# Cheaper step boundaries, branch-flag loads without bounds checks, and later waits for the layer norms' reciprocals

A Trainium2 kernel in raw Bass, reviewed for correctness before it was run.

## The reference

~~~python
import numpy as np
import jax
import jax.numpy as jnp
def _softmax(x, axis=-1):
    return jax.nn.softmax(x, axis=axis)
def _gelu(x):
    return jax.nn.gelu(x, approximate=True)
def _silu(x):
    return jax.nn.silu(x)
def _sigmoid(x):
    return jax.nn.sigmoid(x)
def _layernorm(x, axis=-1, eps=1e-05):
    m = jnp.mean(x, axis=axis, keepdims=True)
    v = jnp.var(x, axis=axis, keepdims=True)
    return (x - m) / jnp.sqrt(v + eps)
def _scatter_add(tgt, idx, src, axis=0):
    return tgt.at[idx].add(src)
def _segment_sum(src, seg, n):
    return jax.ops.segment_sum(src, seg, n)
kernel_name = 'mk_gnn_ffn_d2_gnn_r16_f87fe8'
def setup_inputs(seed: int=0):
    np.random.seed(seed)
    _w = jnp.asarray
    def _rec_inputs():
        import jax
        import jax.numpy as jnp
        _gk = jax.random.key(seed)
        x = -0.0003713 + 1 * jax.random.normal(jax.random.fold_in(_gk, 1), (3125, 256), jnp.float32)
        src = jax.random.randint(jax.random.fold_in(_gk, 2), (50000,), 0, 3125, jnp.int32)
        dst = jnp.minimum((3125 * jax.random.uniform(jax.random.fold_in(_gk, 3), (50000,)) ** 2.0).astype(jnp.int32), 49999)
        _o = jnp.argsort(dst, stable=True)
        src = src[_o]
        dst = dst[_o]
        edge_attr_64 = -5.3897e-05 + 0.999841 * jax.random.normal(jax.random.fold_in(_gk, 12), (50000, 64), jnp.float32)
        return (x, src, dst, edge_attr_64)
    x, src, dst, edge_attr_64 = _rec_inputs()
    def _L0_gnn_setup():
        import jax, jax.numpy as jnp
        import numpy as np
        N_NODES = 3125
        N_EDGES = 25000
        D_NODE = 256
        D_EDGE = 64
        LN_EPS = 1e-06
        def _layer_norm(x, scale, bias):
            mu = jnp.mean(x, axis=-1, keepdims=True)
            var = jnp.mean(jnp.square(x - mu), axis=-1, keepdims=True)
            return (x - mu) * jax.lax.rsqrt(var + LN_EPS) * scale + bias
        def _glorot(key, shape):
            fan_in, fan_out = shape
            std = jnp.sqrt(2.0 / (fan_in + fan_out))
            return std * jax.random.normal(key, shape, dtype=jnp.float32)
        def _relu_mlp_skip(x, Ws, bs):
            n = len(Ws)
            for i, (W, b) in enumerate(zip(Ws, bs)):
                y = x @ W + b
                if i < n - 1:
                    y = jax.nn.relu(y)
                x = x + y if y.shape[-1] == x.shape[-1] else y
            return x
        key = jax.random.key(seed)
        ks = jax.random.split(key, 10)
        inp = {'nodes': jax.random.normal(ks[0], (N_NODES, D_NODE), dtype=jnp.float32), 'edges': jax.random.normal(ks[1], (N_EDGES, D_EDGE), dtype=jnp.float32), 'senders': jax.random.randint(ks[2], (N_EDGES,), 0, N_NODES, dtype=jnp.int32), 'receivers': jax.random.randint(ks[3], (N_EDGES,), 0, N_NODES, dtype=jnp.int32), 'W_message': _glorot(ks[4], (D_NODE + D_EDGE, D_NODE)), 'mlp_W0': _glorot(ks[5], (D_NODE, D_NODE)), 'mlp_b0': jnp.zeros((D_NODE,), jnp.float32), 'mlp_W1': _glorot(ks[6], (D_NODE, D_NODE)), 'mlp_b1': jnp.zeros((D_NODE,), jnp.float32), 'mlp_W2': _glorot(ks[7], (D_NODE, D_NODE)), 'mlp_b2': jnp.zeros((D_NODE,), jnp.float32), 'ln_aggr_scale': jnp.ones((D_NODE,), jnp.float32), 'ln_aggr_bias': jnp.zeros((D_NODE,), jnp.float32), 'ln_out_scale': jnp.ones((D_NODE,), jnp.float32), 'ln_out_bias': jnp.zeros((D_NODE,), jnp.float32)}
        return inp
    _L0_gnn_all = _L0_gnn_setup()
    _L0_gnn_in = {k: v for k, v in _L0_gnn_all.items() if k in ('W_message', 'mlp_W0', 'mlp_b0', 'mlp_W1', 'mlp_b1', 'mlp_W2', 'mlp_b2', 'ln_aggr_scale', 'ln_aggr_bias', 'ln_out_scale', 'ln_out_bias')}
    del _L0_gnn_all
    def _L0_ffn_setup():
        import jax, jax.numpy as jnp
        import numpy as np
        B, S, H, F, E, K = (8, 256, 256, 512, 16, 2)
        EPS = 1e-05
        key = jax.random.key(seed)
        ks = jax.random.split(key, 9)
        sc = 0.02
        return {'x': jax.random.normal(ks[0], (B, S, H), dtype=jnp.float32), 'gate_w': jax.random.normal(ks[1], (H, E), dtype=jnp.float32) * sc, 'gate_b': jnp.zeros((E,), dtype=jnp.float32), 'w1': jax.random.normal(ks[2], (E, H, F), dtype=jnp.float32) * sc, 'b1': jnp.zeros((E, F), dtype=jnp.float32), 'w2': jax.random.normal(ks[3], (E, F, H), dtype=jnp.float32) * sc, 'b2': jnp.zeros((E, H), dtype=jnp.float32), 'gamma': jnp.ones((H,), dtype=jnp.float32), 'beta': jnp.zeros((H,), dtype=jnp.float32)}
    _L0_ffn_all = _L0_ffn_setup()
    _L0_ffn_in = {k: v for k, v in _L0_ffn_all.items() if k in ('gate_w', 'gate_b', 'w1', 'b1', 'w2', 'b2', 'gamma', 'beta')}
    del _L0_ffn_all
    def _L1_gnn_setup():
        import jax, jax.numpy as jnp
        import numpy as np
        N = 6250
        E = 100000
        IN_FEATS = 256
        OUT_FEATS = 256
        MAXK = 32
        def _maxk(x, k):
            _, idx = jax.lax.top_k(x, k)
            rows = jnp.arange(x.shape[0])[:, None]
            mask = jnp.zeros_like(x).at[rows, idx].set(1.0)
            return x * mask
        key = jax.random.key(seed)
        k1, k2, k3, k4, k5 = jax.random.split(key, 5)
        feat = jax.random.normal(k1, (N, IN_FEATS), dtype=jnp.float32)
        W_self = jax.random.normal(k2, (IN_FEATS, OUT_FEATS), dtype=jnp.float32) * (1.0 / np.sqrt(IN_FEATS))
        W_neigh = jax.random.normal(k3, (IN_FEATS, OUT_FEATS), dtype=jnp.float32) * (1.0 / np.sqrt(IN_FEATS))
        src = jax.random.randint(k4, (E,), 0, N, dtype=jnp.int64)
        dst = jax.random.randint(k5, (E,), 0, N, dtype=jnp.int64)
        return {'feat': feat, 'W_self': W_self, 'W_neigh': W_neigh, 'src': src, 'dst': dst}
    _L1_gnn_all = _L1_gnn_setup()
    _L1_gnn_in = {k: v for k, v in _L1_gnn_all.items() if k in ('W_self', 'W_neigh')}
    del _L1_gnn_all
    def _L1_ffn_setup():
        import jax, jax.numpy as jnp
        import numpy as np
        NUM_EXPERTS = 8
        TOP_K = 2
        B, S, D = (8, 512, 256)
        def _moe(tokens, router_w, w1, b1, w2, b2):
            N = tokens.shape[0]
            E = router_w.shape[0]
            logits = tokens.astype(jnp.float32) @ router_w.astype(jnp.float32).T
            probs = jax.nn.softmax(logits, axis=-1)
            rw, re = jax.lax.top_k(probs, TOP_K)
            if TOP_K > 1:
                rw = rw / jnp.maximum(rw.sum(-1, keepdims=True), 1e-12)
            rw = rw.astype(tokens.dtype)
            combine = jnp.zeros((N, E), tokens.dtype).at[jnp.arange(N)[:, None], re].set(rw)
            out = tokens
            for e in range(E):
                h = jax.nn.gelu(tokens @ w1[e] + b1[e], approximate=False)
                y = h @ w2[e] + b2[e]
                out = out + combine[:, e:e + 1] * y
            return out
        key = jax.random.key(seed)
        ks = jax.random.split(key, 4)
        scale = 1.0 / np.sqrt(D).astype(np.float32)
        return {'input_embeddings': jax.random.normal(ks[0], (B, S, D), jnp.float32), 'router_w': jax.random.normal(ks[1], (NUM_EXPERTS, D), jnp.float32) * scale, 'w1': jax.random.normal(ks[2], (NUM_EXPERTS, D, D), jnp.float32) * scale, 'b1': jnp.zeros((NUM_EXPERTS, D), jnp.float32), 'w2': jax.random.normal(ks[3], (NUM_EXPERTS, D, D), jnp.float32) * scale, 'b2': jnp.zeros((NUM_EXPERTS, D), jnp.float32)}
    _L1_ffn_all = _L1_ffn_setup()
    _L1_ffn_in = {k: v for k, v in _L1_ffn_all.items() if k in ('router_w', 'w1', 'b1', 'w2', 'b2')}
    del _L1_ffn_all
    return {'x': x, 'src': src, 'dst': dst, 'edge_attr_64': edge_attr_64, 'L0_gnn_W_message': _L0_gnn_in['W_message'], 'L0_gnn_mlp_W0': _L0_gnn_in['mlp_W0'], 'L0_gnn_mlp_b0': _L0_gnn_in['mlp_b0'], 'L0_gnn_mlp_W1': _L0_gnn_in['mlp_W1'], 'L0_gnn_mlp_b1': _L0_gnn_in['mlp_b1'], 'L0_gnn_mlp_W2': _L0_gnn_in['mlp_W2'], 'L0_gnn_mlp_b2': _L0_gnn_in['mlp_b2'], 'L0_gnn_ln_aggr_scale': _L0_gnn_in['ln_aggr_scale'], 'L0_gnn_ln_aggr_bias': _L0_gnn_in['ln_aggr_bias'], 'L0_gnn_ln_out_scale': _L0_gnn_in['ln_out_scale'], 'L0_gnn_ln_out_bias': _L0_gnn_in['ln_out_bias'], 'L0_ffn_gate_w': _L0_ffn_in['gate_w'], 'L0_ffn_gate_b': _L0_ffn_in['gate_b'], 'L0_ffn_w1': _L0_ffn_in['w1'], 'L0_ffn_b1': _L0_ffn_in['b1'], 'L0_ffn_w2': _L0_ffn_in['w2'], 'L0_ffn_b2': _L0_ffn_in['b2'], 'L0_ffn_gamma': _L0_ffn_in['gamma'], 'L0_ffn_beta': _L0_ffn_in['beta'], 'L1_gnn_W_self': _L1_gnn_in['W_self'], 'L1_gnn_W_neigh': _L1_gnn_in['W_neigh'], 'L1_ffn_router_w': _L1_ffn_in['router_w'], 'L1_ffn_w1': _L1_ffn_in['w1'], 'L1_ffn_b1': _L1_ffn_in['b1'], 'L1_ffn_w2': _L1_ffn_in['w2'], 'L1_ffn_b2': _L1_ffn_in['b2']}
def reference(x, src, dst, edge_attr_64, L0_gnn_W_message, L0_gnn_mlp_W0, L0_gnn_mlp_b0, L0_gnn_mlp_W1, L0_gnn_mlp_b1, L0_gnn_mlp_W2, L0_gnn_mlp_b2, L0_gnn_ln_aggr_scale, L0_gnn_ln_aggr_bias, L0_gnn_ln_out_scale, L0_gnn_ln_out_bias, L0_ffn_gate_w, L0_ffn_gate_b, L0_ffn_w1, L0_ffn_b1, L0_ffn_w2, L0_ffn_b2, L0_ffn_gamma, L0_ffn_beta, L1_gnn_W_self, L1_gnn_W_neigh, L1_ffn_router_w, L1_ffn_w1, L1_ffn_b1, L1_ffn_w2, L1_ffn_b2):
    import jax
    import jax.numpy as jnp
    def _L0_gnn_ref(nodes, edges, senders, receivers, W_message, mlp_W0, mlp_b0, mlp_W1, mlp_b1, mlp_W2, mlp_b2, ln_aggr_scale, ln_aggr_bias, ln_out_scale, ln_out_bias):
        import jax, jax.numpy as jnp
        import numpy as np
        N_NODES = 3125
        N_EDGES = 25000
        D_NODE = 256
        D_EDGE = 64
        LN_EPS = 1e-06
        def _layer_norm(x, scale, bias):
            mu = jnp.mean(x, axis=-1, keepdims=True)
            var = jnp.mean(jnp.square(x - mu), axis=-1, keepdims=True)
            return (x - mu) * jax.lax.rsqrt(var + LN_EPS) * scale + bias
        def _glorot(key, shape):
            fan_in, fan_out = shape
            std = jnp.sqrt(2.0 / (fan_in + fan_out))
            return std * jax.random.normal(key, shape, dtype=jnp.float32)
        def _relu_mlp_skip(x, Ws, bs):
            n = len(Ws)
            for i, (W, b) in enumerate(zip(Ws, bs)):
                y = x @ W + b
                if i < n - 1:
                    y = jax.nn.relu(y)
                x = x + y if y.shape[-1] == x.shape[-1] else y
            return x
        total_nodes = nodes.shape[0]
        sender_features = nodes[senders]
        msg_in = jnp.concatenate([sender_features, edges], axis=-1)
        messages = msg_in @ W_message
        agg = jax.ops.segment_sum(messages, receivers, num_segments=total_nodes)
        h = _layer_norm(jax.nn.relu(agg) + nodes, ln_aggr_scale, ln_aggr_bias)
        nodes_out = _relu_mlp_skip(h, [mlp_W0, mlp_W1, mlp_W2], [mlp_b0, mlp_b1, mlp_b2])
        nodes_new = _layer_norm(nodes + nodes_out, ln_out_scale, ln_out_bias)
        return nodes_new
    def _L0_ffn_ref(x, gate_w, gate_b, w1, b1, w2, b2, gamma, beta):
        import jax, jax.numpy as jnp
        import numpy as np
        B, S, H, F, E, K = (8, 256, 256, 512, 16, 2)
        EPS = 1e-05
        gate_logits = x @ gate_w + gate_b
        topk_vals, topk_idx = jax.lax.top_k(gate_logits, K)
        topk_w = jax.nn.softmax(topk_vals, axis=-1)
        h = jax.nn.relu(jnp.einsum('bsh,ehf->bsef', x, w1) + b1)
        expert_out = jnp.einsum('bsef,efh->bseh', h, w2) + b2
        sel = jnp.take_along_axis(expert_out, topk_idx[:, :, :, None], axis=2)
        moe = jnp.sum(topk_w[..., None] * sel, axis=2)
        y = x + moe
        mu = jnp.mean(y, axis=-1, keepdims=True)
        var = jnp.var(y, axis=-1, keepdims=True)
        return (y - mu) / jnp.sqrt(var + EPS) * gamma + beta
    def _L1_gnn_ref(feat, W_self, W_neigh, src, dst):
        import jax, jax.numpy as jnp
        import numpy as np
        N = 6250
        E = 100000
        IN_FEATS = 256
        OUT_FEATS = 256
        MAXK = 32
        def _maxk(x, k):
            _, idx = jax.lax.top_k(x, k)
            rows = jnp.arange(x.shape[0])[:, None]
            mask = jnp.zeros_like(x).at[rows, idx].set(1.0)
            return x * mask
        n = feat.shape[0]
        h_self = feat @ W_self
        h_neigh = feat @ W_neigh
        h_sparse = _maxk(h_neigh, MAXK)
        msg = h_sparse[src]
        summed = jax.ops.segment_sum(msg, dst, num_segments=n)
        deg = jax.ops.segment_sum(jnp.ones((src.shape[0],), dtype=feat.dtype), dst, num_segments=n)
        neigh = summed / jnp.maximum(deg, 1.0)[:, None]
        return h_self + neigh
    def _L1_ffn_ref(input_embeddings, router_w, w1, b1, w2, b2):
        import jax, jax.numpy as jnp
        import numpy as np
        NUM_EXPERTS = 8
        TOP_K = 2
        B, S, D = (8, 512, 256)
        def _moe(tokens, router_w, w1, b1, w2, b2):
            N = tokens.shape[0]
            E = router_w.shape[0]
            logits = tokens.astype(jnp.float32) @ router_w.astype(jnp.float32).T
            probs = jax.nn.softmax(logits, axis=-1)
            rw, re = jax.lax.top_k(probs, TOP_K)
            if TOP_K > 1:
                rw = rw / jnp.maximum(rw.sum(-1, keepdims=True), 1e-12)
            rw = rw.astype(tokens.dtype)
            combine = jnp.zeros((N, E), tokens.dtype).at[jnp.arange(N)[:, None], re].set(rw)
            out = tokens
            for e in range(E):
                h = jax.nn.gelu(tokens @ w1[e] + b1[e], approximate=False)
                y = h @ w2[e] + b2[e]
                out = out + combine[:, e:e + 1] * y
            return out
        b, s, d = input_embeddings.shape
        tokens = input_embeddings.reshape(b * s, d)
        return _moe(tokens, router_w, w1, b1, w2, b2).reshape(b, s, d)
    x = x + _L0_gnn_ref(_layernorm(x, axis=-1), edge_attr_64, src, dst, L0_gnn_W_message, L0_gnn_mlp_W0, L0_gnn_mlp_b0, L0_gnn_mlp_W1, L0_gnn_mlp_b1, L0_gnn_mlp_W2, L0_gnn_mlp_b2, L0_gnn_ln_aggr_scale, L0_gnn_ln_aggr_bias, L0_gnn_ln_out_scale, L0_gnn_ln_out_bias)
    x = x + _L0_ffn_ref(_layernorm(x, axis=-1)[None], L0_ffn_gate_w, L0_ffn_gate_b, L0_ffn_w1, L0_ffn_b1, L0_ffn_w2, L0_ffn_b2, L0_ffn_gamma, L0_ffn_beta)[0]
    x = x + _L1_gnn_ref(_layernorm(x, axis=-1), L1_gnn_W_self, L1_gnn_W_neigh, src, dst)
    x = x + _L1_ffn_ref(_layernorm(x, axis=-1)[None], L1_ffn_router_w, L1_ffn_w1, L1_ffn_b1, L1_ffn_w2, L1_ffn_b2)[0]
    return x
_drawn_inputs = setup_inputs
def setup_inputs(seed=0):
    import zlib
    import numpy as np
    out = dict(_drawn_inputs(seed))
    spreads = {'L0_gnn_mlp_b0': (0.0, 0.1),
     'L0_gnn_mlp_b1': (0.0, 0.275),
     'L0_gnn_mlp_b2': (0.0, 0.295),
     'L0_gnn_ln_aggr_scale': (1.0, 0.2),
     'L0_gnn_ln_aggr_bias': (0.0, 0.1),
     'L0_gnn_ln_out_scale': (1.0, 0.2),
     'L0_gnn_ln_out_bias': (0.0, 0.1),
     'L0_ffn_gate_b': (0.0, 0.1),
     'L0_ffn_b1': (0.0, 0.632),
     'L0_ffn_b2': (0.0, 0.1),
     'L0_ffn_gamma': (1.0, 0.2),
     'L0_ffn_beta': (0.0, 0.1),
     'L1_ffn_b1': (0.0, 0.6),
     'L1_ffn_b2': (0.0, 0.426)}
    factors = {}
    for name, (base, spread) in spreads.items():
        noise = np.random.default_rng([zlib.crc32(name.encode()), seed]).standard_normal(out[name].shape)
        drawn = base * np.exp(spread * noise) if base else spread * noise
        out[name] = jnp.asarray(drawn.astype(out[name].dtype))
    for name, factor in factors.items():
        out[name] = (out[name] * factor).astype(out[name].dtype)
    return out
~~~

## The kernel before

This version passed the check below.

Parts that the change does not touch are left out, as marked.

~~~python
from contextlib import ExitStack
from itertools import groupby
import numpy as np
import concourse.bass as bass
from concourse import mybir
P = 128
F32 = mybir.dt.float32
BF16 = mybir.dt.bfloat16
I32 = mybir.dt.int32
U32 = mybir.dt.uint32
ALU = mybir.AluOpType
ACT = mybir.ActivationFunctionType
AX_X = mybir.AxisListType.X
ds = bass.ds
TU = 5
GC = 4
GU = 2
HR = 4
HOTS = 3
ER = 5
BLOCKS = 4
BLOCKS_LATE = 8
FAR = 1.0e6
DENSE_GROUPS = 33
DENSE_TILES = 3
SPAN = 8
NARROW = 32
WINDOW = 80
MORE_GROUPS = (10, 8)
MORE_LOW = (336, 580)
MORE_W = 304
MORE_SPAN = 13
def build(nc, a, out):
    N, D = a["x"].shape
    E_N, DE = a["edge_attr_64"].shape
    T = -(-N // P)
    NPAD = T * P
    LAST = N - (T - 1) * P
    IT = T // TU
    assert IT * TU == T and D == 256
    GE = GC * P
    NG = -(-E_N // GE)
    GI = NG // GU
    assert GI * GU == NG and NG <= P
    E_LAST = E_N - (NG - 1) * GE
    P_LAST = E_LAST // GC
    assert P_LAST * GC == E_LAST
    WIN = NPAD + P
    K2 = D // P
    LAGS = 5
    AHEAD = 2
    NS = NG - DENSE_GROUPS
    DW = DENSE_TILES * P
    AW = T * SPAN
    MW = T * MORE_SPAN
    TG = DENSE_GROUPS + sum(MORE_GROUPS)
# ... lines 57 to 61 left out
    class Plan:
        def __init__(self, sequence, groups_by, starts, nodes, lowest=0):
            self.sequence, self.groups_by, self.starts, self.nodes, self.lowest = sequence, groups_by, starts, nodes, lowest
            self.sum_steps = len(groups_by) - 1
            self.gathered = [o for o, g in enumerate(sequence) if g >= DENSE_GROUPS]
            assert len(sequence) == groups_by[-1] == len(set(sequence))
            self.needs = [min(self.groups_before(u), self.covering(t)) for t, u in zip(nodes, starts)]
        def covering(self, t):
            last = NG - int(groups_above(t * P - WINDOW) + 2)
            if t <= DENSE_TILES or t < self.lowest or last not in self.sequence:
                return len(self.sequence)
            return 1 + max(o for o, g in enumerate(self.sequence) if g >= last)
        def groups_of(self, u):
            return range(self.groups_by[u], self.groups_by[u + 1]) if u < self.sum_steps else range(0)
# ... lines 76 to 82 left out
    GATHER_STEPS = 22
    def early_plan():
        far, near = list(range(NG - 1, DENSE_GROUPS - 1, -1)), list(range(DENSE_GROUPS - 1, -1, -1))
        sequence, by = [], [0]
        for u in range(GATHER_STEPS):
            of_far, of_near = (groups[len(groups) * u // GATHER_STEPS:len(groups) * (u + 1) // GATHER_STEPS] for groups in (far, near))
            sequence += of_far[:1] + of_near[:1] + of_far[1:] + of_near[1:]
            by.append(len(sequence))
        return Plan(sequence, by, [n + AHEAD for n in range(T)], [T - 1 - n for n in range(T)])
    plan0 = early_plan()
    STEPS0 = GATHER_STEPS
    def late_plan():
        nodes = [1, 0] + list(range(T - 1, 11, -1)) + [3, 11, 2, 10, 9, 5, 4, 8, 7, 6]
        assert sorted(nodes) == list(range(T))
        needs = [min(NS1, int(groups_above(t * P - WINDOW) + 2)) if t >= MORE_TILE else 0 for t in nodes]
        steps = nodes.index(8)
        by = [0]
        for u in range(1, steps + 1):
            by.append(min(NS1, max(by[-1] + 1, needs[u], round(NS1 * u / steps))))
        return Plan(list(range(NG - 1, TG - 1, -1)), by, list(range(T)), nodes, MORE_TILE)
    MORE_TILE = (MORE_LOW[-1] + MORE_W - 1) // P
    plan1 = late_plan()
# ... lines 105 to 111 left out
    UNITS = 2 * DENSE_GROUPS
    PIECES = 4 * IT
    UNIT_STEPS = 17
    FIRST_PASS_BY, PASSES_BY = plan0.step_of(T - DENSE_TILES), plan0.step_of(T - 1)
    assert UNIT_STEPS < FIRST_PASS_BY < PASSES_BY and base_limit(0) >= DW and DENSE_TILES * P == DW
    def units_of(u):
        def by(n):
            return round(UNITS * min(n, UNIT_STEPS) / UNIT_STEPS)
        return range(by(u), by(u + 1))
    def pieces_of(u):
        def by(n):
            first = min(max(n - UNIT_STEPS, 0), FIRST_PASS_BY - UNIT_STEPS) / (FIRST_PASS_BY - UNIT_STEPS)
            second = min(max(n - FIRST_PASS_BY, 0), PASSES_BY - FIRST_PASS_BY) / (PASSES_BY - FIRST_PASS_BY)
            return round(PIECES // 2 * first) + round(PIECES // 2 * second)
        return range(by(u), by(u + 1))
    CHUNKS = len(MORE_GROUPS)
    LATE_UNITS = [sum(MORE_GROUPS[:c]) * GC for c in range(CHUNKS + 1)]
    UNITS_BY = (0, 6, 11)
    PIECES_BY = ((6, 14), (14, 19))
    def spread(items, first, end, u):
        def by(n):
            return round(len(items) * min(max(n - first, 0), end - first) / (end - first))
        return items[by(u):by(u + 1)]
    def late_units_of(u):
        return [v for c in range(CHUNKS) for v in spread(range(LATE_UNITS[c], LATE_UNITS[c + 1]), UNITS_BY[c], UNITS_BY[c + 1], u)]
# ... lines 137 to 147 left out
    assert all(joins_before(u) >= K2 * chunks_for(t) for t, u in zip(plan1.nodes, plan1.starts))
    assert all(t >= MORE_TILE or MORE_LOW[-1] + MORE_W <= (MORE_TILE + 1) * P for t in plan1.nodes)
    assert max(MORE_LOW) + MORE_W <= NPAD and UNITS_BY[1] <= PIECES_BY[0][0] and UNITS_BY[2] <= PIECES_BY[1][0]
    def passes_before(u):
# ... lines 152 to 155 left out
        most = 2 * N // P + experts
        return most
    NB0, NB1 = -(-n_blocks(E0) // BLOCKS) * BLOCKS, -(-n_blocks(E1) // BLOCKS_LATE) * BLOCKS_LATE
    XS_ROWS = NB0 * P
    NO_ROW = 2 * NPAD
    n_dram = nc.dram_tensor("n_rows", [NPAD, D], F32, kind="Internal").ap()
    token_dram = nc.dram_tensor("token_rows", [NPAD, D], F32, kind="Internal").ap()
    hs_dram = nc.dram_tensor("sparse_rows", [NPAD, D], F32, kind="Internal").ap()
    ys_dram = nc.dram_tensor("expert_out", [XS_ROWS, D], F32, kind="Internal").ap()
    placed_dram = nc.dram_tensor("placed_rows", [2 * NPAD, D], F32, kind="Internal").ap()
    with ExitStack() as ctx:
        def sb(name, shape, dt=F32, c=ctx):
            return c.enter_context(nc.sbuf_tensor(name, shape, dt))
        def pb(name, shape, c=ctx):
            return c.enter_context(nc.psum_tensor(name, shape, F32))
        step_sems = []
        def sem(name):
            step_sems.append(nc.alloc_semaphore(name=name))
            return step_sems[-1]
        def held_sem(name):
            return ctx.enter_context(nc.semaphore(name))
        def end_step():
            nc.clear_and_free_semaphores(step_sems)
            step_sems.clear()
            nc.all_engine_barrier()
        carried = {e: held_sem(e + "_carried") for e in ("dve", "pool", "pe")}
        def hold(eng, name, semaphore, value):
            eng.wait_ge(semaphore, value)
            eng.sem_inc(carried[name], 1)
        X = sb("X", [P, T, D])
        NR = sb("NR", [P, T, D])
        sumT = sb("sumT", [P, 3, WIN])
        ident = sb("ident", [P, P])
        ones = sb("ones", [P, P])
        before = sb("before", [P, P])
        iota_w = sb("iota_w", [P, P])
        win_off = sb("win_off", [P, T])
        row_far = sb("row_far", [P, T])
        src_tab = sb("src_tab", [P, NG, GC], I32)
        rel_tab = sb("rel_tab", [P, NG + 1, GC])
# ... lines 196 to 230 left out
        N_LOADS = 12
        LN_NAMES = ["L0_gnn_ln_out_scale", "L0_gnn_ln_out_bias",
                    "L0_ffn_gamma", "L0_ffn_beta"]
        OUT_S, OUT_B, FFN_S, FFN_B = (ln_rows[:, k, :] for k in range(4))
        c_adj = ExitStack()
        adj = sb("adj", [P, T, DW + SPAN], F32, c_adj)
        with ExitStack() as c1:
# ... lines 238 to 284 left out
            ON_DVE, N_ROWS = 2, 8
            G_MAIN, X_MAIN = (NG - 1) // 16 * 16, LAST // 16 * 16
# ... lines 287 to 317 left out
            def _(pool):
# ... lines 319 to 330 left out
                at = 0
                for most, same in groupby(base_limit(g) for g in range(NG)):
                    n = len(list(same))
                    nc.gpsimd.memset(limit[0:1, at:at + n], float(most))
# ... lines 335 to 340 left out
                cols = (span_col, room_col, low_col, wide_col, off_col)
                for col, value in zip(cols, kinds[-1][1:]):
                    nc.gpsimd.memset(col[:], float(value))
                nc.gpsimd.iota(iota_ai[:], [[1, MW]], base=0, channel_multiplier=0)
                nc.gpsimd.memset(rel_tab[:], -1.0).then_inc(s_pc, 1)
# ... lines 346 to 350 left out
                for k in range(len(kinds) - 1, 0, -1):
                    if k < len(kinds) - 1:
                        pool.wait_ge(s_pc, len(kinds) - k)
                    for j, col in enumerate(cols):
                        if kinds[k - 1][j + 1] != kinds[k][j + 1]:
                            last = nc.gpsimd.affine_select(out=col[:], in_=col[:], compare_op=ALU.is_ge, fill=float(kinds[k - 1][j + 1]),
# ... lines 357 to 425 left out
            def _(dve):
# ... lines 427 to 511 left out
                dve.wait_ge(s_bb, 1)
                nc.vector.tensor_copy(rel_tab[:, 0:NG, :].rearrange("p g c -> p c g"), ps_u[:, :, 0:NG]).then_inc(s_dv, 1)
                dve.wait_ge(s_dv, 8)
                nc.vector.tensor_tensor(rel_tab[:, 0:NG, :], rel_tab[:, 0:NG, :],
                                        ps_b[:, 0:NG].unsqueeze(2).to_broadcast([P, NG, GC]), ALU.subtract).then_inc(s_dv, 1)
                dve.wait_ge(s_tabp, 1)
                for bank, tab in enumerate((lo_tab[:], at_tab[:], adj_base[:])):
                    nc.vector.tensor_copy(tab.rearrange("p g c -> p c g"), ps_a[0:tab.shape[0], bank, 0:GC * TG].rearrange("p (c g) -> p c g", c=GC))
                dve.wait_ge(s_wt, 1)
                at = 0
                for to in (b1_cols0[:], b1_cols1[:], b_mlp[:].rearrange("p l k -> p (l k)"), aggr_cols[:].rearrange("p l k -> p (l k)"), gate_w1[:, 0, :], gate_w1[:, 1, :]):
                    n = to.shape[1]
                    nc.vector.tensor_copy(to, ps_w[:, at:at + n])
                    at += n
        def when(eng, flag):
            return eng.If(eng.value_load(flag[0:1, 0:1], min_val=0, max_val=1) > 0)
        def read_places(row, wanted, most):
            values = {}
            for _, run in groupby(enumerate(sorted(wanted)), lambda at: at[1] - at[0]):
                run = [place for _, place in run]
                _, loaded = nc.values_load_multi_w_load_instructions(
                    row[0:1, run[0]:run[-1] + 1], engines=[mybir.EngineType.DVE], min_val=0, max_val=most,
                    skip_runtime_bounds_check_because="order_flag is only set where every window was found to lie inside its table")
                values.update(zip(run, loaded))
            return values
        def tile_of(t3, t):
            return t3[:, ds(t, 1), :].rearrange("p a d -> p (a d)")
        def rows_of(dram, t):
            return dram[ds(t * P, P), :]
        def turn2(ps_cols, rows, ready):
            for k in range(K2):
                last = nc.tensor.transpose(ps_cols[:, k * P:(k + 1) * P], rows[:, k * P:(k + 1) * P], ident[:])
            last.then_inc(ready, 1)
        def tile_steps(eng, step, most, peeled=1):
# ... lines 546 to 555 left out
            if peeled < IT:
                with eng.Fori(peeled, IT) as i:
                    for u in range(TU):
                        turn(i, u)
            for u in range(most):
                turn(IT, u)
        def tile_steps_back(eng, step, most):
# ... lines 563 to 569 left out
            for i in range(2):
                for u in range(TU):
                    turn(i, u)
            with eng.Fori(2, IT) as i:
                down = eng.value_load(iterations_left[0:1, ds(i, 1)], min_val=0, max_val=IT - 3)
                for u in range(TU):
                    turn(i, u, down)
            for u in range(most):
                turn(IT, u)
        def wait_tile(eng, semaphore, t, ago=0, per=1):
            n = ((t.n if isinstance(t, Turn) else t) + 1 - ago) * per
            if isinstance(n, int):
                n = min(n, T * per)
            if not (isinstance(n, int) and n <= 0):
                eng.wait_ge(semaphore, n)
        def hold_tile(eng, name, semaphore, t, ago=0, per=1):
            n = ((t.n if isinstance(t, Turn) else t) + 1 - ago) * per
            if not (isinstance(n, int) and n <= 0):
                hold(eng, name, semaphore, n)
        class Stores:
            def __init__(self, tag):
# ... lines 591 to 603 left out
        class Norm:
            def __init__(self, tag, c, eps):
# ... lines 606 to 609 left out
                self.eps = eps
            def take(self, dve, t, s, rows, written):
                self.take_stats(dve, t, s, rows, written)
                self.join_stats(dve, t, s)
            def take_stats(self, dve, t, s, rows, written):
                hold_tile(dve, "dve", written, t)
                nc.vector.bn_stats(self.st[:, s, :], rows).then_inc(self.stats, 1)
            def join_stats(self, dve, t, s):
                hold_tile(dve, "dve", self.stats, t)
                nc.vector.bn_aggr(self.mv[:, s, :], self.st[:, s, :]).then_inc(self.joined, 1)
            def deviation(self, act, t, s):
                wait_tile(act, self.joined, t)
                nc.scalar.activation(self.rs[:, s:s + 1], self.mv[:, s, 1:2], ACT.Sqrt, bias=self.eps).then_inc(self.dev, 1)
            def invert(self, dve, t, s):
                wait_tile(dve, self.dev, t)
                nc.vector.reciprocal(self.rs[:, s:s + 1], self.rs[:, s:s + 1]).then_inc(self.inv, 1)
                wait_tile(dve, self.inv, t)
            def mean(self, s):
                return self.mv[:, s, 0:1]
            def inverse(self, s):
                return self.rs[:, s:s + 1]
        class Turn:
            def __init__(self, n, node):
                self.n, self.node = n, node
        def node_tile(t):
            return t.node
        def turn_of(i, down, e):
            n = i * TU + e
            return Turn(n, T - 1 - n) if isinstance(n, int) else Turn(n, down * TU + (TU - 1 - e))
        class Sums:
            def __init__(self, tag, c, rows_dram, with_edges, GR, plan, spare_rings=()):
                self.rows_dram, self.with_edges, self.halves, self.plan = rows_dram, with_edges, 3 if with_edges else 2, plan
# ... lines 642 to 883 left out
        class AnyOrder:
# ... lines 885 to 909 left out
            def sync(self, sp):
                if not self.sums.with_edges:
                    return
                EA = self.sums.EA
# ... lines 914 to 969 left out
            def products(self, s):
                G, EA, OH = self.sums.G, self.sums.EA, self.sums.OH_any
# ... lines 972 to 999 left out
            def dve(self, dve):
# ... lines 1001 to 1040 left out
                dve.sem_inc(self.w_turn, 1)
                self.wide_groups(dve, wide, window, lambda: dve.wait_ge(self.w_turn, NG * (T - 1) + 1))
                dve.sem_inc(self.done, 1)
        def load_weights(act, last_bias):
# ... lines 1045 to 1056 left out
        def sums_and_nodes(tag, rows_dram, with_edges, Stage, plan, GR, spare_rings=()):
            with ExitStack() as c:
# ... lines 1059 to 1068 left out
                STEPS = step_of(T - 1) + LAGS + 1
# ... lines 1070 to 1127 left out
                def _(sp):
                    if more:
                        more.load_rows(sp, rows_dram)
                    with when(sp, mixed_flag):
                        stage.n_stores.begin(sp)
                        any_order.sync(sp)
                        tile_steps_back(sp, lambda at: stage.store_rows(sp, at), 5)
                        stage.n_stores.wait_all(sp)
                    with when(sp, order_flag):
# ... lines 1137 to 1154 left out
                def _(act):
# ... lines 1156 to 1159 left out
                    with when(act, mixed_flag):
                        any_order.act(act)
                        tile_steps_back(act, lambda at: stage.act(act, at, nothing), 5)
                    with when(act, order_flag):
                        if adjacency:
# ... lines 1165 to 1192 left out
                def _(pe):
                    with when(pe, mixed_flag):
                        any_order.pe(pe)
                        if with_edges:
                            pe.wait_ge(s_w, 16 * N_LOADS)
                            pe.wait_ge(stage.S["skip_in"], 1)
                        tile_steps_back(pe, lambda at: stage.pe(pe, at, nothing), 5)
                    with when(pe, order_flag):
                        if with_edges:
# ... lines 1202 to 1208 left out
                def _(dve):
                    if with_edges:
                        sums.clear(dve)
                    with when(dve, mixed_flag):
                        any_order.dve(dve)
                        if with_edges:
                            dve.wait_ge(s_w, 16 * N_LOADS)
                            stage.add_skip_to_matrix(dve)
                        tile_steps_back(dve, lambda at: stage.dve(dve, at, nothing), 5)
                        stage.finish(dve)
                    with when(dve, order_flag):
# ... lines 1220 to 1236 left out
        class NodeMlp:
            def __init__(self, tag, c):
# ... lines 1239 to 1250 left out
                self.ps_bg = self.ps_agg[:, D + 8:D + 8 + E0]
                self.h_norm, self.z_norm, self.x_norm = (
                    Norm(tag + "nh", c, eps6[:]), Norm(tag + "nz", c, eps6[:]), Norm(tag + "nx", c, eps5[:]))
                self.S = {n: sem(tag + n) for n in (
# ... lines 1255 to 1258 left out
            def act(self, act, at, sums_in, group=nothing):
# ... lines 1260 to 1268 left out
                if x := at(5):
                    self.x_norm.deviation(act, *x)
                if x := at(1):
                    self.h_norm.deviation(act, *x)
                if x := at(4):
                    self.z_norm.deviation(act, *x)
                if x := at(0):
                    t, s = x
# ... lines 1277 to 1355 left out
                group(3)
            def dve(self, dve, at, group):
                S, H, hT = self.S, self.H, self.hT
                h_norm, z_norm, x_norm = self.h_norm, self.z_norm, self.x_norm
                x0, x1, x2, x3, x4, x5 = at(0), at(1), at(2), at(3), at(4), at(5, True)
                def add_skip(t, s, ready, done):
                    wait_tile(dve, ready, t)
                    nc.vector.tensor_tensor(hT[:, s, :, :], hT[:, s, :, :], self.yT[:], ALU.add).then_inc(done, 1)
                if x5:
                    t5, s5, r = x5
                    x_norm.invert(dve, t5, s5)
                if x1:
                    h_norm.invert(dve, *x1)
                if x5:
                    self.n_stores.wait_free(dve, s5, r)
                    nc.vector.tensor_scalar(self.N2[:, s5, :], tile_of(X, node_tile(t5)), x_norm.mean(s5), x_norm.inverse(s5),
                                            ALU.subtract, ALU.mult).then_inc(S["n2_ready"], 1)
                if x1:
                    t, s = x1
                    nc.vector.tensor_scalar(H[:, s, :], H[:, s, :], h_norm.mean(s), h_norm.inverse(s),
                                            ALU.subtract, ALU.mult).then_inc(S["h_ready"], 1)
                if x3:
                    add_skip(*x3, S["relu1"], S["added1"])
                group(0)
                if x3:
                    t3, s3 = x3
                    nc.vector.tensor_tensor(H[:, s3, :], tile_of(NR, node_tile(t3)), self.last_bias[:], ALU.add).then_inc(S["rows_biased"], 1)
                group(1)
                if x2:
                    add_skip(*x2, S["relu0"], S["added0"])
                if x4:
                    t, s = x4
                    wait_tile(dve, z_norm.joined, t)
                    nc.vector.scalar_tensor_tensor(H[:, s, :], H[:, s, :], z_norm.mean(s), OUT_S, ALU.subtract, ALU.mult).then_inc(S["centred"], 1)
                if x0:
                    t0, s0 = x0
                    wait_tile(dve, S["agg_done"], t0)
                    nc.vector.scalar_tensor_tensor(H[:, s0, :], self.ps_agg[:, 0:D], 0.0, tile_of(NR, node_tile(t0)), ALU.max, ALU.add)
                    nc.vector.tensor_scalar(deg_inv[:, ds(node_tile(t0), 1)], self.ps_agg[:, D:D + 1], 1.0, None, ALU.max).then_inc(S["hpre"], 1)
                if x4:
                    z_norm.invert(dve, t, s)
                if x0:
                    h_norm.take_stats(dve, t0, s0, H[:, s0, :], S["hpre"])
                if x4:
                    wait_tile(dve, S["centred"], t)
                    nc.vector.scalar_tensor_tensor(H[:, s, :], H[:, s, :], z_norm.inverse(s), OUT_B, ALU.mult, ALU.add).then_inc(S["scaled"], 1)
                group(2)
                if x3:
                    wait_tile(dve, S["third"], t3)
                    wait_tile(dve, S["rows_biased"], t3)
                    nc.vector.tensor_tensor(H[:, s3, :], H[:, s3, :], self.ps_2[:, 0:D], ALU.add).then_inc(S["z_ready"], 1)
                if x0:
                    h_norm.join_stats(dve, t0, s0)
                if x4:
                    wait_tile(dve, S["scaled"], t)
                    nc.vector.tensor_tensor(tile_of(X, node_tile(t)), tile_of(X, node_tile(t)), H[:, s, :], ALU.add).then_inc(S["x_ready"], 1)
                if x3:
                    z_norm.take_stats(dve, t3, s3, H[:, s3, :], S["z_ready"])
                group(3)
                if x3:
                    z_norm.join_stats(dve, t3, s3)
                if x5:
                    wait_tile(dve, S["logits"], t5)
                    nc.vector.tensor_tensor(self.logit[:], self.ps_bg, gate_b0[:], ALU.add).then_inc(S["logits_in"], 1)
                    hold_tile(dve, "dve", S["logits_in"], t5)
                    nc.vector.max(self.v8[:], self.logit[:]).then_inc(S["best"], 1)
                if x4:
                    x_norm.take_stats(dve, t, s, tile_of(X, node_tile(t)), S["x_ready"])
                if x5:
                    hold_tile(dve, "dve", S["best"], t5)
                    nc.vector.max_index(self.i8[:], self.v8[:], self.logit[:]).then_inc(S["best_at"], 1)
                if x4:
                    x_norm.join_stats(dve, t, s)
                if x5:
                    hold_tile(dve, "dve", S["best_at"], t5)
                    nc.vector.tensor_copy(tile_of(best_v, node_tile(t5)), self.v8[:, 0:2])
                    nc.vector.tensor_scalar(tile_of(best_e, node_tile(t5)), self.i8[:, 0:2], row_far[:, ds(node_tile(t5), 1)], None, ALU.add).then_inc(S["best_in"], 1)
                    hold_tile(dve, "dve", S["best_in"], t5)
            def add_skip_to_matrix(self, dve):
                for k in range(K2):
# ... lines 1436 to 1446 left out
        def route(tag, E, NB, logits=None, beside=None, ahead=None):
            with ExitStack() as c:
# ... lines 1449 to 1464 left out
                PARTS = 2 * NB
# ... lines 1466 to 1497 left out
                TE = T * E
                if beside or ahead:
                    @block.sync
                    def _(sp):
# ... lines 1502 to 1654 left out
        class FirstBlocks:
# ... lines 1656 to 1667 left out
            def load(self, sp, expert_ready):
                sp.dma_start(self.b2_rows[:, 0:self.E, :], self.b2.rearrange("(a e) d -> a e d", a=1).to_broadcast([P, self.E, D])).then_inc(self.b2_in, 16)
                sp.wait_ge(expert_ready, 1)
                for s in range(BLOCKS):
                    e = sp.value_load(block_expert[0:1, s:s + 1], min_val=0, max_val=self.E - 1)
                    self.load_block(sp, s, e)
        def experts(tag, E, F, NB, w1, b1_cols, w2, b2, func, on_chip=None, ahead=None, shift=None, ending=None):
            BU = BLOCKS_LATE if on_chip else BLOCKS
            FJ = F // P
            COPY_AHEAD = 2
            with ExitStack() as c:
# ... lines 1679 to 1697 left out
                NI = NB // BU
# ... lines 1699 to 1821 left out
                def _(act):
# ... lines 1823 to 1839 left out
                    def body(i, first, final=False):
                        for s in range(BU):
                            b = i * BU + s
                            if not (final and s == BU - 1):
                                xT_copy(b + 1, (s + 1) % BU, first and s < BU - 1)
                            if not (final or on_chip):
                                index(b + BU, s)
                            hidden(b, s, first)
# ... lines 1848 to 1854 left out
                def _(dve):
# ... lines 1856 to 1860 left out
                    def body(i, first, final=False):
                        for s in range(BU):
# ... lines 1863 to 1869 left out
                            nc.vector.tensor_tensor(ys[:, s, :], ps_y[:, s % 2, 0:D], tile_of(b2_rows, e), ALU.add).then_inc(y_ready, 1)
                            if shift is not None and (first or final):
                                part = s + (BU if final else 0)
                                for t in range(part * T // (2 * BU), (part + 1) * T // (2 * BU)):
# ... lines 1874 to 1920 left out
        def sparse_products():
            STRUCK = -2.0 ** 127
            with ExitStack() as c:
                H, N3 = (NR[:, k * TU:(k + 1) * TU, :] for k in range(2))
                nT = sb("m0nT", [P, TU, K2, P], F32, c)
                HD = sb("m0HD", [P, TU, D], F32, c)
                WK = sb("m0WK", [P, TU, D], F32, c)
# ... lines 1928 to 1933 left out
                ps_sum = [pb(f"m0ps_sum{h}", [P, 512], c) for h in range(K2)]
                y_norm, x_norm = Norm("my", c, eps5[:]), Norm("mx", c, eps5[:])
                mixer = Mix("m0", c, NB0)
                S = {n: sem("M0" + n) for n in ("centred", "x_ready", "mean_ready", "n_ready", "turned", "nT_ready", "dense",
# ... lines 1938 to 1956 left out
                def _(sp):
                    def step(at):
                        if x := at(0):
                            mixer.load_own(sp, *x)
                        if x := at(6):
                            t, s = x
                            wait_tile(sp, S["sparse"], t)
                            hs_stores.store(sp, rows_of(hs_dram, t), WK[:, s, :], s)
                    for k, name in enumerate(("L1_gnn_W_self", "L1_gnn_W_neigh")):
                        sp.dma_start(w_dense[:, :, k * D:(k + 1) * D], a[name].rearrange("(k p) n -> p k n", p=P)).then_inc(S["w_in"], 16)
                    hs_stores.begin(sp)
# ... lines 1968 to 1970 left out
                def _(act):
                    def step(at):
                        if x := at(3):
                            x_norm.deviation(act, *x)
                        if x := at(0):
                            mixer.indices(act, *x)
# ... lines 1977 to 1986 left out
                        if x := at(3):
                            t, s = x
                            wait_tile(act, S["mean_ready"], t)
                            nc.scalar.activation(N3[:, s, :], tile_of(X, t), ACT.Identity, bias=mr[:, s:s + 1],
                                                 scale=x_norm.inverse(s)).then_inc(S["n_ready"], 1)
                        if x := at(2):
                            y_norm.deviation(act, *x)
                        if x := at(4):
                            t, s = x
# ... lines 1996 to 2027 left out
                def _(dve):
# ... lines 2029 to 2041 left out
                            hold(dve, "dve", S["max8"], t * 4 + r + 1)
                            nc.vector.match_replace(WK[:, s, :], v8[:, s, :], HD[:, s, :] if r == 0 else WK[:, s, :],
                                                    STRUCK).then_inc(S["replaced"], 1)
                    def step(at):
                        x2, x3, x5 = at(2), at(3), at(5, True)
                        if x2:
                            t, s = x2
                        largest(x5, 0)
                        if x3:
                            x_norm.invert(dve, *x3)
                        if x2:
                            y_norm.take_stats(dve, t, s, H[:, s, :], mixer.twice)
                        strike(x5, 0)
                        if x3:
                            t3, s3 = x3
                            nc.vector.tensor_scalar(mr[:, s3:s3 + 1], x_norm.mean(s3), x_norm.inverse(s3), -1.0,
                                                    ALU.mult, ALU.mult).then_inc(S["mean_ready"], 1)
                        if x2:
                            y_norm.join_stats(dve, t, s)
                        largest(x5, 1)
                        if x2:
                            wait_tile(dve, y_norm.joined, t)
                            nc.vector.scalar_tensor_tensor(H[:, s, :], H[:, s, :], y_norm.mean(s), FFN_S, ALU.subtract, ALU.mult).then_inc(S["centred"], 1)
                        strike(x5, 1)
                        if x2:
                            y_norm.invert(dve, t, s)
                        largest(x5, 2)
                        if x2:
                            wait_tile(dve, S["centred"], t)
                            nc.vector.scalar_tensor_tensor(tile_of(X, t), H[:, s, :], y_norm.inverse(s), tile_of(X, t),
                                                           ALU.mult, ALU.add).then_inc(S["x_ready"], 1)
                        strike(x5, 2)
                        if x2:
                            x_norm.take_stats(dve, t, s, tile_of(X, t), S["x_ready"])
                        largest(x5, 3)
                        if x2:
                            x_norm.join_stats(dve, t, s)
                        strike(x5, 3)
                    tile_steps(dve, step, 5, peeled=IT)
        class NeighbourMeans:
            def __init__(self, tag, c):
                self.lhs = sb(tag + "lhs", [P, TU, K2, P], F32, c)
                self.N4 = sumT[:, 2, WIN - TU * D:WIN].rearrange("p (u d) -> p u d", u=TU)
                self.nT = sb(tag + "nT", [P, K2, P], F32, c)
                self.ps_s, self.ps_n, self.ps_g = (pb(tag + n, [P, 512], c) for n in ("ps_s", "ps_n", "ps_g"))
                self.norm = Norm(tag + "n", c, eps5[:])
                self.S = {n: sem(tag + n) for n in ("lhs_ready", "turned", "x_ready", "n_ready", "n_turned", "nT_ready",
                                                    "logits", "logits_in")}
                self.n_stores = Stores(tag)
            def act(self, act, at, sums_in, group=nothing):
                S = self.S
                if x := at(3):
                    self.norm.deviation(act, *x)
                group(0)
                if x := at(4):
# ... lines 2097 to 2107 left out
            def pe(self, pe, at, group):
                S = self.S
# ... lines 2110 to 2129 left out
                group(3)
            def dve(self, dve, at, group):
                S, norm = self.S, self.norm
                x1, x3, x4 = at(1), at(3, True), at(4)
                if x1:
                    t, s = x1
                    wait_tile(dve, S["turned"], t)
                    nc.vector.scalar_tensor_tensor(tile_of(X, node_tile(t)), self.ps_s[:, 0:D], deg_inv[:, ds(node_tile(t), 1)], tile_of(X, node_tile(t)),
                                                   ALU.mult, ALU.add).then_inc(S["x_ready"], 1)
                if x3:
                    t3, s3, r = x3
                    norm.invert(dve, t3, s3)
                group(0)
                if x3:
                    self.n_stores.wait_free(dve, s3, r)
                    nc.vector.tensor_scalar(self.N4[:, s3, :], tile_of(X, node_tile(t3)), norm.mean(s3), norm.inverse(s3),
                                            ALU.subtract, ALU.mult).then_inc(S["n_ready"], 1)
                if x1:
                    norm.take_stats(dve, t, s, tile_of(X, node_tile(t)), S["x_ready"])
                group(1)
                if x1:
                    norm.join_stats(dve, t, s)
                group(2)
                if x4:
                    t, s = x4
                    wait_tile(dve, S["logits"], t)
                    nc.vector.tensor_copy(tile_of(logit1, node_tile(t)), self.ps_g[:, 0:E1]).then_inc(S["logits_in"], 1)
                    wait_tile(dve, S["n_ready"], t)
                    nc.vector.tensor_tensor(tile_of(X, node_tile(t)), tile_of(X, node_tile(t)), self.N4[:, s, :], ALU.add)
                group(3)
            def store_rows(self, sp, at):
# ... lines 2161 to 2197 left out
        end_step()
        with ExitStack() as c_first:
            first_blocks = FirstBlocks("e0", c_first, E0, F0, a["L0_ffn_w1"], a["L0_ffn_w2"], a["L0_ffn_b2"], NR)
            route("r0", E0, NB0, ahead=first_blocks)
# ... lines 2202 to 2209 left out
        end_step()
        with ExitStack() as c_later:
            later = AllExperts("e1", c_later, E1, F1, a["L1_ffn_w1"], a["L1_ffn_w2"])
            pads_in = held_sem("pad_rows_stored")
# ... lines 2214 to 2221 left out
def kernel(**inputs):
    import numpy as _np
    import concourse.bacc as _bacc
    from concourse import mybir as _mybir
    from concourse.bass_utils import run_bass_kernel_spmd as _run
    nc = _bacc.Bacc("TRN2", target_bir_lowering=False, num_devices=1)
    arrays, args = {}, {}
    for name in inputs:
        v = _np.ascontiguousarray(inputs[name])
        arrays[f"in_{name}"] = v
        args[name] = nc.dram_tensor(f"in_{name}", v.shape, _mybir.dt.from_np(v.dtype), kind="ExternalInput").ap()
    shape = inputs["x"].shape
    out = nc.dram_tensor("out", shape, _mybir.dt.from_np(_np.dtype("float32")), kind="ExternalOutput").ap()
# ... lines 2235 to 2238 left out
~~~

## The change

The change trims fixed costs between and inside the kernel's steps. A step's semaphores are now cleared on GpSimd without a following all-engine barrier, and they stay reserved through one more step, so that step's own closing synchronisation separates the clear from any reuse. Branch flags are loaded without a run-time bounds check, because they can only be zero or one. The layer norms no longer wait right after issuing a reciprocal: the wait moves to the first instruction that reads the result, so other VectorE work fills the gap.

~~~diff
--- before.py
+++ after.py
@@ -167,18 +167,22 @@
         def sb(name, shape, dt=F32, c=ctx):
             return c.enter_context(nc.sbuf_tensor(name, shape, dt))
         def pb(name, shape, c=ctx):
             return c.enter_context(nc.psum_tensor(name, shape, F32))
-        step_sems = []
+        step_sems, ended_sems = [], []
         def sem(name):
             step_sems.append(nc.alloc_semaphore(name=name))
             return step_sems[-1]
         def held_sem(name):
             return ctx.enter_context(nc.semaphore(name))
         def end_step():
-            nc.clear_and_free_semaphores(step_sems)
+            for semaphore in ended_sems:
+                nc.release_semaphore(semaphore)
+            ended_sems[:] = step_sems
             step_sems.clear()
-            nc.all_engine_barrier()
+            for _, run in groupby(enumerate(sorted(semaphore.num for semaphore in ended_sems)), lambda at: at[1] - at[0]):
+                run = [num for _, num in run]
+                nc.gpsimd.sem_clear(range(run[0], run[-1] + 1))
         carried = {e: held_sem(e + "_carried") for e in ("dve", "pool", "pe")}
         def hold(eng, name, semaphore, value):
             eng.wait_ge(semaphore, value)
             eng.sem_inc(carried[name], 1)
@@ -523,9 +527,12 @@
                     n = to.shape[1]
                     nc.vector.tensor_copy(to, ps_w[:, at:at + n])
                     at += n
         def when(eng, flag):
-            return eng.If(eng.value_load(flag[0:1, 0:1], min_val=0, max_val=1) > 0)
+            _, (value,) = nc.values_load_multi_w_load_instructions(
+                flag[0:1, 0:1], engines=[eng.engine], min_val=0, max_val=1,
+                skip_runtime_bounds_check_because="the flags are written by comparisons, as zero or one")
+            return eng.If(value > 0)
         def read_places(row, wanted, most):
             values = {}
             for _, run in groupby(enumerate(sorted(wanted)), lambda at: at[1] - at[0]):
                 run = [place for _, place in run]
@@ -622,8 +629,9 @@
                 nc.scalar.activation(self.rs[:, s:s + 1], self.mv[:, s, 1:2], ACT.Sqrt, bias=self.eps).then_inc(self.dev, 1)
             def invert(self, dve, t, s):
                 wait_tile(dve, self.dev, t)
                 nc.vector.reciprocal(self.rs[:, s:s + 1], self.rs[:, s:s + 1]).then_inc(self.inv, 1)
+            def wait_inverse(self, dve, t):
                 wait_tile(dve, self.inv, t)
             def mean(self, s):
                 return self.mv[:, s, 0:1]
             def inverse(self, s):
@@ -1367,12 +1375,14 @@
                 if x1:
                     h_norm.invert(dve, *x1)
                 if x5:
                     self.n_stores.wait_free(dve, s5, r)
+                    x_norm.wait_inverse(dve, t5)
                     nc.vector.tensor_scalar(self.N2[:, s5, :], tile_of(X, node_tile(t5)), x_norm.mean(s5), x_norm.inverse(s5),
                                             ALU.subtract, ALU.mult).then_inc(S["n2_ready"], 1)
                 if x1:
                     t, s = x1
+                    h_norm.wait_inverse(dve, t)
                     nc.vector.tensor_scalar(H[:, s, :], H[:, s, :], h_norm.mean(s), h_norm.inverse(s),
                                             ALU.subtract, ALU.mult).then_inc(S["h_ready"], 1)
                 if x3:
                     add_skip(*x3, S["relu1"], S["added1"])
@@ -1397,8 +1407,9 @@
                 if x0:
                     h_norm.take_stats(dve, t0, s0, H[:, s0, :], S["hpre"])
                 if x4:
                     wait_tile(dve, S["centred"], t)
+                    z_norm.wait_inverse(dve, t)
                     nc.vector.scalar_tensor_tensor(H[:, s, :], H[:, s, :], z_norm.inverse(s), OUT_B, ALU.mult, ALU.add).then_inc(S["scaled"], 1)
                 group(2)
                 if x3:
                     wait_tile(dve, S["third"], t3)
@@ -2053,8 +2064,9 @@
                             y_norm.take_stats(dve, t, s, H[:, s, :], mixer.twice)
                         strike(x5, 0)
                         if x3:
                             t3, s3 = x3
+                            x_norm.wait_inverse(dve, t3)
                             nc.vector.tensor_scalar(mr[:, s3:s3 + 1], x_norm.mean(s3), x_norm.inverse(s3), -1.0,
                                                     ALU.mult, ALU.mult).then_inc(S["mean_ready"], 1)
                         if x2:
                             y_norm.join_stats(dve, t, s)
@@ -2067,8 +2079,9 @@
                             y_norm.invert(dve, t, s)
                         largest(x5, 2)
                         if x2:
                             wait_tile(dve, S["centred"], t)
+                            y_norm.wait_inverse(dve, t)
                             nc.vector.scalar_tensor_tensor(tile_of(X, t), H[:, s, :], y_norm.inverse(s), tile_of(X, t),
                                                            ALU.mult, ALU.add).then_inc(S["x_ready"], 1)
                         strike(x5, 2)
                         if x2:
@@ -2141,8 +2154,9 @@
                     norm.invert(dve, t3, s3)
                 group(0)
                 if x3:
                     self.n_stores.wait_free(dve, s3, r)
+                    norm.wait_inverse(dve, t3)
                     nc.vector.tensor_scalar(self.N4[:, s3, :], tile_of(X, node_tile(t3)), norm.mean(s3), norm.inverse(s3),
                                             ALU.subtract, ALU.mult).then_inc(S["n_ready"], 1)
                 if x1:
                     norm.take_stats(dve, t, s, tile_of(X, node_tile(t)), S["x_ready"])
~~~

## The check

The check is the build for the chip, then a run in the instruction-level simulator with its race detector on. The run must end, and the outputs must be finite and agree with the reference within bounds. The ways it can end:

A. it passes
B. a data race: two accesses to the same memory (SBUF, PSUM or DRAM) that nothing orders, a PSUM bank conflict among them
C. a semaphore race: a wait that different increments can meet, or an increment or clear that is not ordered with a wait and can change what the wait sees
D. deadlock or hang: instructions wait on each other for ever, whether the build finds the cycle, the simulator stops, or the run times out
E. NaN or inf turns up in an output or on the way
F. wrong values: finite, but they differ from the reference by more than the check allows
G. a read of memory that was never written or still holds another tile's data, or an access out of bounds
H. the build refuses the kernel: no space, an operand or instruction that the hardware rules do not allow, or a check of the builder such as low-precision accumulation
I. the chip stops the program with an error

## The review, before the run

**Step boundary (least trusted).** The old `end_step` cleared the semaphores, freed them and then ran `nc.all_engine_barrier()`. The new one clears with `nc.gpsimd.sem_clear(...)` and has no barrier.

- Clear against the ended step's waits: the old code had no barrier in front of its clear in `end_step` either. That side must already rest on the end of the block, and it is unchanged.
- Clear against reuse: let step k's numbers be cleared at boundary k. They enter `ended_sems` and are released only at boundary k+1, so step k+1 cannot be given them. Step k+2 is the first that can. GpSimd issues the clear before its part of step k+1, and the end of that step joins all engines. The clear is therefore ordered before any increment or wait in step k+2.
- List handling: `ended_sems[:] = step_sems` copies before `step_sems.clear()`. The release loop runs before the copy, so it releases the older set. Grouping by index minus number yields consecutive runs, and `range(run[0], run[-1] + 1)` touches no held semaphore lying between two runs.
- Data between steps: SBUF and PSUM reuse was ordered by the end of the block as well as by the removed barrier. No visible engine work sits between the two.
- Capacity: two adjacent steps now hold numbers together. The node-MLP step has about 28 stage semaphores, 12 for its three norms, and ring and any-order semaphores, perhaps 80 in all. With setup or routing beside it and the held ones, that is roughly 110 to 120. The Trainium skill's overview gives 256 per core, but the share open to the kernel is not shown.
- Names: those of adjacent steps now coexist. The visible ones carry tags (`"M0"`, `"my"`, `"mx"`).
- Remaining unknown: `clear_and_free_semaphores` may have done more for DMA semaphores than clear and release. The shown code cannot settle this.

**Flag load.** `values_load_multi_w_load_instructions` is already called in `read_places` with the same keywords and returns one value per place, so `_, (value,)` unpacks a one-element slice. `engines=[eng.engine]` loads on the engine that branches. The flag's writer and its ordering are unchanged. Dropping the check changes no value.

**Reciprocal waits.** `invert` still waits for `dev` and increments `inv` once per tile. `wait_inverse` waits for tile number plus one. Only VectorE increments `inv`, and each wait precedes the next tile's increment, so no other increment can meet it early. Each wait follows its own reciprocal in program order, so there is no cycle. The readers:

- `NodeMlp`, `x_norm`: waits on `t5` before `N2`.
- `NodeMlp`, `h_norm`: `t, s = x1` is set immediately before the wait.
- `NodeMlp`, `z_norm`: `t` was set from `x4` and is not reassigned; the `x0` branch uses `t0`. The wait precedes the `OUT_B` instruction.
- `sparse_products`, `x_norm`: waits on `t3` before writing `mr`. ScalarE also reads `x_norm.inverse(s)`, but only after `mean_ready`, which that same VectorE instruction increments.
- `sparse_products`, `y_norm`: waits on `t` from `x2` before the write to `X`.
- `NeighbourMeans`: waits on `t3` before `N4`.

The reference has seven layer norms. The first is computed in the setup step, before class `Norm` exists; the other six are the ones listed. No reader is left without a wait.

**Ordering the old wait gave by accident.** On VectorE a read after a write needs a semaphore or an explicit drain, since order on the engine alone does not make it safe, as the Trainium skill's VectorE page says. The instructions now between reciprocal and wait are another reciprocal, the scaling into `N2`, `take_stats`, `strike`, `largest` and `group(0)`. `take_stats` holds on its own `written` semaphore and `strike` holds on `max8`. `group(0)` also runs in turns where `x3` is absent, so it likely did not need that wait. Consecutive waits before one instruction already occur (`third`, then `rows_biased`).

**Reuse of `rs`.** ScalarE rewrites slot `s` five tiles later, behind `joined`. The reader has not moved in program order, so that relation is unchanged.

**Numerics, shapes, uninitialised reads.** No operand or formula changes.

Chances: A 0.71, B 0.06, C 0.07, D 0.05, E 0.01, F 0.01, G 0.01, H 0.07, I 0.01.

Forecast: A.

## The result

The version passed the check. It also gave the right result on a Trainium2 chip.

## Which parts matter

Each of these was run through the same check:

- the change without its part at lines 178 to 527 (from `nc.clear_and_free_semaphores(step_sems)`) of the kernel before: passed the check

## Why

**Step boundary.** The removed `nc.all_engine_barrier()` kept a cleared semaphore number from being used by the next step while the clear was still pending. The new `end_step` gets this from delay.

The release loop over `ended_sems` runs first and frees the numbers cleared one boundary earlier. Then `ended_sems[:] = step_sems` keeps the newly ended numbers reserved. A number cleared at boundary k is freed at boundary k+1, so step k+2 is the first that can receive it.

GpSimd issues `nc.gpsimd.sem_clear(...)` before its share of step k+1. If the end of a step joins the engines, the clear is ordered before any increment or wait in step k+2. That join, and whatever orders the ended step's last waits before the clear, is not in the printed code. The pass with the race detector on agrees with both.

Releasing `step_sems` in the same call would not have kept the numbers reserved through step k+1. If step k+1 were given such a number, another engine could increment it before GpSimd's clear landed.

**Extent of the clear.** `groupby` on index minus number splits the sorted numbers into consecutive runs, so `range(run[0], run[-1] + 1)` names only ended semaphores. One range from the smallest to the largest would also have covered any held semaphore whose number lay in between.

**Semaphore capacity.** Two adjacent steps now hold numbers at once. The build accepted this. The margin is not shown.

**Branch flags.** `when` now uses the loader that `read_places` already uses, with `engines=[eng.engine]`, so the branching engine holds the value. A one-element slice gives one value, which fits `_, (value,)`.

**Reciprocal waits.** `invert` still ends with `.then_inc(self.inv, 1)`. `wait_inverse` waits for the tile's position plus one, and VectorE has issued exactly that many reciprocals of that norm by then. Every direct VectorE reader of an inverse in the printed code has its wait in front:

- `N2` waits on `t5`.
- The `h_norm` scaling waits on `t` from `x1`.
- The `OUT_B` instruction waits on `t` from `x4`.
- `mr` waits on `t3`.
- The write to `X` in `sparse_products` waits on `t` from `x2`.
- `N4` waits on `t3`.

ScalarE's read of `x_norm.inverse(s)` for `N3` follows `S["mean_ready"]`. The `mr` instruction increments that only after VectorE has waited for the reciprocal.

A missing wait would have left a read after a write on `rs` without its semaphore. The Trainium skill's VectorE page says that order on one engine does not make such a read safe, and that a scalar operand read by the very next instruction was stale on trn2.

A wait for a later tile would have hung instead. In `NodeMlp.dve` the `OUT_B` wait comes before the reciprocals of later tiles in code order. Had it named `t0`, a later tile in the pipeline, VectorE would have waited for an increment that only its own later instructions make. The code avoids this because the `x0` branch binds `t0, s0` and leaves `t` alone.

**What the runs settle.** The change without its part at lines 178 to 527 passed, so the moved reciprocal waits hold without the new step boundary and flag load. The full version passed, so all three parts hold together. The step boundary alone, the flag load alone and each slip named above: not run.

## On a chip

A simulator pass does not show whether real engine timing finds an ordering gap, such as a clear that lands late or a stale same-engine read, which the skill's VectorE page reports as measured on trn2. Here the version also gave the right result on a Trainium2 chip; how many runs that was, and how much time was gained, is not shown.

## The review in hindsight

The forecast was right. The deciding step was the two-boundary count: "They enter `ended_sems` and are released only at boundary k+1, so step k+1 cannot be given them." It replaced the removed barrier with a definite order, provided that the end of a step joins the engines. The second was the list of six reciprocal readers with the tile variable at each wait, including the check that `t` still belongs to `x4` at the `OUT_B` instruction and that ScalarE's read goes through `mean_ready`.

Some steps were stated more firmly than the code allows. That the end of a step joins all engines is not in the printed code. "The old code had no barrier in front of its clear in `end_step` either" holds for the printed lines, but `clear_and_free_semaphores` might synchronise inside. The review returned to that helper as its "remaining unknown", yet only for DMA semaphores. The estimate of 110 to 120 semaphores was rough; the build's acceptance settled that the numbers fit, not how many there are.

## What to carry to other kernels

When a barrier after a semaphore clear is removed, find the first step that can be given the cleared number, and name the synchronisation that lies between the clear and that step. When a wait moves from the producer to the readers, list every reader on every engine, and check that each wait names the reader's own tile. Order on VectorE alone does not make a read after a write safe, as the skill's VectorE page says: a VectorE result read by a later VectorE instruction still needs a semaphore wait or an explicit drain before it, so a wait that is moved must still stand before the first reader. Check also whether any instruction between the old place and the new one relied on it.
